# Expert up-projections: the low weight part contracts over 64 rows, with a copy of the high rows of f on the upper partitions

A Trainium2 kernel in raw Bass, reviewed for correctness before it was run.

## The reference

~~~python
import numpy as np
import jax
import jax.numpy as jnp
def _softmax(x, axis=-1):
    return jax.nn.softmax(x, axis=axis)
def _gelu(x):
    return jax.nn.gelu(x, approximate=True)
def _silu(x):
    return jax.nn.silu(x)
def _sigmoid(x):
    return jax.nn.sigmoid(x)
def _layernorm(x, axis=-1, eps=1e-05):
    m = jnp.mean(x, axis=axis, keepdims=True)
    v = jnp.var(x, axis=axis, keepdims=True)
    return (x - m) / jnp.sqrt(v + eps)
def _scatter_add(tgt, idx, src, axis=0):
    return tgt.at[idx].add(src)
def _segment_sum(src, seg, n):
    return jax.ops.segment_sum(src, seg, n)
kernel_name = 'mk_lm_tower_d1_tok_ids256_r4_1c4cf9'
def setup_inputs(seed: int=0):
    np.random.seed(seed)
    _w = jnp.asarray
    def _rec_inputs():
        import jax
        import jax.numpy as jnp
        _rk = jax.random.key(seed)
        x = jax.random.randint(jax.random.fold_in(_rk, 1), (8, 256), 0, 64, jnp.int32)
        return x
    x = _rec_inputs()
    def _L0_tok_setup():
        import jax, jax.numpy as jnp
        import numpy as np
        from jax import lax
        E, H, NL, K, NCH, V = (32, 64, 6, 3, 4, 64)
        B, L = (16, 4096)
        def _causal_conv(x, w, b, dilation):
            k = w.shape[2]
            out = lax.conv_general_dilated(x, w, window_strides=(1,), padding=[((k - 1) * dilation, 0)], rhs_dilation=(dilation,), dimension_numbers=('NCH', 'OIH', 'NCH'))
            return out + b[None, :, None]
        key = jax.random.key(seed)
        ks = jax.random.split(key, 16)
        s_e = 1.0 / np.sqrt(E)
        s_h = 1.0 / np.sqrt(H)
        s_c = 1.0 / np.sqrt(H * K)
        return {'byte_sequence': jax.random.randint(ks[0], (B, L), 0, V, dtype=jnp.int64), 'channel_id': 0, 'byte_embed': jax.random.normal(ks[1], (V, E), jnp.float32), 'channel_embed': jax.random.normal(ks[2], (NCH, E), jnp.float32), 'start_token': jax.random.normal(ks[3], (E,), jnp.float32), 'in_w': jax.random.normal(ks[4], (H, E), jnp.float32) * s_e, 'in_b': jnp.zeros((H,), jnp.float32), 'conv_w': jax.random.normal(ks[5], (NL, H, H, K), jnp.float32) * s_c, 'conv_b': jnp.zeros((NL, H), jnp.float32), 'pw_w': jax.random.normal(ks[6], (NL, H, H), jnp.float32) * s_h, 'pw_b': jnp.zeros((NL, H), jnp.float32), 'out1_w': jax.random.normal(ks[7], (H, H), jnp.float32) * s_h, 'out1_b': jnp.zeros((H,), jnp.float32), 'out2_w': jax.random.normal(ks[8], (V, H), jnp.float32) * s_h, 'out2_b': jnp.zeros((V,), jnp.float32)}
    _L0_tok_all = _L0_tok_setup()
    _L0_tok_in = {k: v for k, v in _L0_tok_all.items() if k in ('byte_embed', 'channel_embed', 'start_token', 'in_w', 'in_b', 'conv_w', 'conv_b', 'pw_w', 'pw_b', 'out1_w', 'out1_b', 'out2_w', 'out2_b')}
    del _L0_tok_all
    def _L0_attn_setup():
        import jax, jax.numpy as jnp
        import numpy as np
        key = jax.random.key(seed)
        k1, k2, k3 = jax.random.split(key, 3)
        b, n_t, n, n_h = (8, 256, 64, 8)
        s = jax.random.normal(k1, (b, n_t, n), dtype=jnp.float32)
        Q = jax.random.normal(k2, (n_h, n, n), dtype=jnp.float32) * 0.02
        E = jax.random.normal(k3, (n_h, n, n), dtype=jnp.float32) * 0.02
        return {'s': s, 'Q': Q, 'E': E}
    _L0_attn_all = _L0_attn_setup()
    _L0_attn_in = {k: v for k, v in _L0_attn_all.items() if k in ('Q', 'E')}
    del _L0_attn_all
    def _L0_ffn_setup():
        import jax, jax.numpy as jnp
        import numpy as np
        B, T, C = (64, 96, 64)
        NH, NKV = (4, 2)
        HD = C // NH
        NREP = NH // NKV
        NE, TOPK = (8, 2)
        HID = int(8 / 3 * C)
        EPS_RMS = 1e-06
        def _rope_tables(t_len):
            inv_freq = 1.0 / 10000.0 ** (np.arange(0, HD, 2, dtype=np.float32) / HD)
            t = np.arange(t_len, dtype=np.float32)
            freqs = np.outer(t, inv_freq)
            emb = np.concatenate([freqs, freqs], axis=-1)
            return (jnp.asarray(np.cos(emb)), jnp.asarray(np.sin(emb)))
        def _rotate_half(x):
            h = x.shape[-1] // 2
            return jnp.concatenate([-x[..., h:], x[..., :h]], axis=-1)
        def _rmsnorm(v, w):
            return v * jax.lax.rsqrt(jnp.mean(v * v, axis=-1, keepdims=True) + EPS_RMS) * w
        key = jax.random.key(seed)
        ks = jax.random.split(key, 10)
        s = lambda k, shape: jax.random.normal(k, shape, jnp.float32) * 0.02
        return {'x': jax.random.normal(ks[0], (B, T, C), jnp.float32), 'ln1_w': jnp.ones((C,), jnp.float32), 'ln2_w': jnp.ones((C,), jnp.float32), 'wq': s(ks[1], (NH * HD, C)), 'wk': s(ks[2], (NKV * HD, C)), 'wv': s(ks[3], (NKV * HD, C)), 'wo': s(ks[4], (C, C)), 'router_w': s(ks[5], (NE, C)), 'w1': s(ks[6], (NE, HID, C)), 'w2': s(ks[7], (NE, C, HID)), 'w3': s(ks[8], (NE, HID, C))}
    _L0_ffn_all = _L0_ffn_setup()
    _L0_ffn_in = {k: v for k, v in _L0_ffn_all.items() if k in ('ln1_w', 'ln2_w', 'wq', 'wk', 'wv', 'wo', 'router_w', 'w1', 'w2', 'w3')}
    del _L0_ffn_all
    return {'x': x, 'L0_tok_byte_embed': _L0_tok_in['byte_embed'], 'L0_tok_channel_embed': _L0_tok_in['channel_embed'], 'L0_tok_start_token': _L0_tok_in['start_token'], 'L0_tok_in_w': _L0_tok_in['in_w'], 'L0_tok_in_b': _L0_tok_in['in_b'], 'L0_tok_conv_w': _L0_tok_in['conv_w'], 'L0_tok_conv_b': _L0_tok_in['conv_b'], 'L0_tok_pw_w': _L0_tok_in['pw_w'], 'L0_tok_pw_b': _L0_tok_in['pw_b'], 'L0_tok_out1_w': _L0_tok_in['out1_w'], 'L0_tok_out1_b': _L0_tok_in['out1_b'], 'L0_tok_out2_w': _L0_tok_in['out2_w'], 'L0_tok_out2_b': _L0_tok_in['out2_b'], 'L0_attn_Q': _L0_attn_in['Q'], 'L0_attn_E': _L0_attn_in['E'], 'L0_ffn_ln1_w': _L0_ffn_in['ln1_w'], 'L0_ffn_ln2_w': _L0_ffn_in['ln2_w'], 'L0_ffn_wq': _L0_ffn_in['wq'], 'L0_ffn_wk': _L0_ffn_in['wk'], 'L0_ffn_wv': _L0_ffn_in['wv'], 'L0_ffn_wo': _L0_ffn_in['wo'], 'L0_ffn_router_w': _L0_ffn_in['router_w'], 'L0_ffn_w1': _L0_ffn_in['w1'], 'L0_ffn_w2': _L0_ffn_in['w2'], 'L0_ffn_w3': _L0_ffn_in['w3']}
def reference(x, L0_tok_byte_embed, L0_tok_channel_embed, L0_tok_start_token, L0_tok_in_w, L0_tok_in_b, L0_tok_conv_w, L0_tok_conv_b, L0_tok_pw_w, L0_tok_pw_b, L0_tok_out1_w, L0_tok_out1_b, L0_tok_out2_w, L0_tok_out2_b, L0_attn_Q, L0_attn_E, L0_ffn_ln1_w, L0_ffn_ln2_w, L0_ffn_wq, L0_ffn_wk, L0_ffn_wv, L0_ffn_wo, L0_ffn_router_w, L0_ffn_w1, L0_ffn_w2, L0_ffn_w3):
    import jax
    import jax.numpy as jnp
    def _L0_tok_ref(byte_sequence, channel_id, byte_embed, channel_embed, start_token, in_w, in_b, conv_w, conv_b, pw_w, pw_b, out1_w, out1_b, out2_w, out2_b):
        import jax, jax.numpy as jnp
        import numpy as np
        from jax import lax
        E, H, NL, K, NCH, V = (32, 64, 6, 3, 4, 64)
        B, L = (16, 4096)
        def _causal_conv(x, w, b, dilation):
            k = w.shape[2]
            out = lax.conv_general_dilated(x, w, window_strides=(1,), padding=[((k - 1) * dilation, 0)], rhs_dilation=(dilation,), dimension_numbers=('NCH', 'OIH', 'NCH'))
            return out + b[None, :, None]
        Bb, Ll = byte_sequence.shape
        emb = byte_embed[byte_sequence]
        start = jnp.broadcast_to(start_token[None, None, :], (Bb, 1, emb.shape[-1]))
        shifted = jnp.concatenate([start, emb[:, :-1]], axis=1)
        xin = shifted + channel_embed[channel_id][None, None, :]
        x = jnp.einsum('ble,he->bhl', xin, in_w) + in_b[None, :, None]
        n_layers = conv_w.shape[0]
        for i in range(n_layers):
            h = jax.nn.gelu(_causal_conv(x, conv_w[i], conv_b[i], 2 ** i), approximate=False)
            h = jax.nn.gelu(jnp.einsum('bhl,oh->bol', h, pw_w[i]) + pw_b[i][None, :, None], approximate=False)
            x = x + h
        h = jax.nn.gelu(jnp.einsum('bhl,oh->bol', x, out1_w) + out1_b[None, :, None], approximate=False)
        logits = jnp.einsum('bhl,oh->bol', h, out2_w) + out2_b[None, :, None]
        logits = jnp.transpose(logits, (0, 2, 1))
        return jax.nn.log_softmax(logits, axis=-1)
    def _L0_attn_ref(s, Q, E):
        import jax, jax.numpy as jnp
        import numpy as np
        n_t = s.shape[1]
        qs = jnp.einsum('bti,hij->bhtj', s, Q)
        Omega = jnp.einsum('bhtj,buj->bhtu', qs, s)
        mask = jnp.tril(jnp.ones((n_t, n_t), dtype=s.dtype))
        Omega = Omega * mask
        es = jnp.einsum('hij,buj->bhui', E, s)
        r = jnp.einsum('bhtu,bhui->bti', Omega, es)
        return r
    def _L0_ffn_ref(x, ln1_w, ln2_w, wq, wk, wv, wo, router_w, w1, w2, w3):
        import jax, jax.numpy as jnp
        import numpy as np
        B, T, C = (64, 96, 64)
        NH, NKV = (4, 2)
        HD = C // NH
        NREP = NH // NKV
        NE, TOPK = (8, 2)
        HID = int(8 / 3 * C)
        EPS_RMS = 1e-06
        def _rope_tables(t_len):
            inv_freq = 1.0 / 10000.0 ** (np.arange(0, HD, 2, dtype=np.float32) / HD)
            t = np.arange(t_len, dtype=np.float32)
            freqs = np.outer(t, inv_freq)
            emb = np.concatenate([freqs, freqs], axis=-1)
            return (jnp.asarray(np.cos(emb)), jnp.asarray(np.sin(emb)))
        def _rotate_half(x):
            h = x.shape[-1] // 2
            return jnp.concatenate([-x[..., h:], x[..., :h]], axis=-1)
        def _rmsnorm(v, w):
            return v * jax.lax.rsqrt(jnp.mean(v * v, axis=-1, keepdims=True) + EPS_RMS) * w
        Bx, Tx, Cx = x.shape
        h = _rmsnorm(x, ln1_w)
        q = (h @ wq.T).reshape(Bx, Tx, NH, HD).transpose(0, 2, 1, 3)
        k = (h @ wk.T).reshape(Bx, Tx, NKV, HD).transpose(0, 2, 1, 3)
        v = (h @ wv.T).reshape(Bx, Tx, NKV, HD).transpose(0, 2, 1, 3)
        cos, sin = _rope_tables(Tx)
        cos, sin = (cos[None, None], sin[None, None])
        q = q * cos + _rotate_half(q) * sin
        k = k * cos + _rotate_half(k) * sin
        k = jnp.repeat(k, NREP, axis=1)
        v = jnp.repeat(v, NREP, axis=1)
        scores = jnp.einsum('bhtd,bhsd->bhts', q, k) / jnp.sqrt(jnp.float32(HD))
        causal = jnp.tril(jnp.ones((Tx, Tx), dtype=bool))
        scores = jnp.where(causal[None, None], scores, jnp.float32(-1e+30))
        att = jax.nn.softmax(scores, axis=-1)
        y = jnp.einsum('bhts,bhsd->bhtd', att, v).transpose(0, 2, 1, 3).reshape(Bx, Tx, Cx)
        x = x + y @ wo.T
        flat = _rmsnorm(x, ln2_w).reshape(-1, Cx)
        probs = jax.nn.softmax(flat @ router_w.T, axis=-1)
        tp, ti = jax.lax.top_k(probs, TOPK)
        tp = tp / (jnp.sum(tp, axis=-1, keepdims=True) + 1e-09)
        weights = jnp.sum(tp[..., None] * jax.nn.one_hot(ti, NE, dtype=flat.dtype), axis=1)
        out = jnp.zeros_like(flat)
        for e in range(NE):
            hh = jax.nn.silu(flat @ w1[e].T) * (flat @ w3[e].T)
            out = out + weights[:, e:e + 1] * (hh @ w2[e].T)
        return x + out.reshape(Bx, Tx, Cx)
    h = _L0_tok_ref(x, 0, L0_tok_byte_embed, L0_tok_channel_embed, L0_tok_start_token, L0_tok_in_w, L0_tok_in_b, L0_tok_conv_w, L0_tok_conv_b, L0_tok_pw_w, L0_tok_pw_b, L0_tok_out1_w, L0_tok_out1_b, L0_tok_out2_w, L0_tok_out2_b)
    h = h + _L0_attn_ref(_layernorm(h, axis=-1), L0_attn_Q, L0_attn_E)
    h = h + _L0_ffn_ref(_layernorm(h, axis=-1), L0_ffn_ln1_w, L0_ffn_ln2_w, L0_ffn_wq, L0_ffn_wk, L0_ffn_wv, L0_ffn_wo, L0_ffn_router_w, L0_ffn_w1, L0_ffn_w2, L0_ffn_w3)
    return h
_drawn_inputs = setup_inputs
def setup_inputs(seed=0):
    import zlib
    import numpy as np
    out = dict(_drawn_inputs(seed))
    spreads = {'L0_tok_in_b': (0.0, 0.1),
     'L0_tok_conv_b': (0.0, 0.1),
     'L0_tok_pw_b': (0.0, 0.1),
     'L0_tok_out1_b': (0.0, 0.1),
     'L0_tok_out2_b': (0.0, 0.1),
     'L0_ffn_ln1_w': (1.0, 0.6),
     'L0_ffn_ln2_w': (1.0, 0.6)}
    factors = {'L0_tok_start_token': 4.532,
     'L0_ffn_wq': 8.0,
     'L0_ffn_wk': 8.0,
     'L0_ffn_wv': 8.0,
     'L0_ffn_wo': 8.0,
     'L0_ffn_router_w': 8.0,
     'L0_ffn_w1': 8.0,
     'L0_ffn_w2': 8.0,
     'L0_ffn_w3': 8.0}
    for name, (base, spread) in spreads.items():
        noise = np.random.default_rng([zlib.crc32(name.encode()), seed]).standard_normal(out[name].shape)
        drawn = base * np.exp(spread * noise) if base else spread * noise
        out[name] = jnp.asarray(drawn.astype(out[name].dtype))
    for name, factor in factors.items():
        out[name] = (out[name] * factor).astype(out[name].dtype)
    return out
~~~

## The kernel before

This version passed the check below.

Parts that the change does not touch are left out, as marked.

~~~python
import concourse.bass as bass
from concourse import mybir
from contextlib import ExitStack
import numpy as np
B, T, C, V, EMB = 8, 256, 64, 64, 32
LAYERS, TAPS, PAD = 6, 3, 64
HEADS = 8
NH, NKV, HD = 4, 2, 16
NE, HID, MAIN = 8, 170, 128
REM = HID - MAIN
PAIRS, TILES, P = 4, 16, 128
RC = 3
CH = NE + RC
ORDER = (8, 0, 1, 2, 9, 3, 4, 5, 10, 6, 7)
PLACE = {j: i for i, j in enumerate(ORDER)}
FREED = (1, 0, 0, 1, 2, 1, 2, 2, 3, 3, 3)
FILLED = (3, 6, 8, 11)
NEG = -1e30
ROW_M = 6 * HD
K_ROWS = ROW_M + 3 * NH
ATT_SCALE, FFN_SCALE, HH_SCALE = 64.0, 16.0, 4.0
def tower(nc, x, tcn_w, tcn_b, out2_b, emb, in_b, attn_q, attn_e, qkv_w, wo_t, ln1, ln2, router,
          w1m, w1r, w3m, w3r, w2m, w2r, cos_t, sin_t, out):
    f32, f16, bf16, i32 = mybir.dt.float32, mybir.dt.float16, mybir.dt.bfloat16, mybir.dt.int32
    ALU = mybir.AluOpType
    ACT = mybir.ActivationFunctionType
    AX = mybir.AxisListType.X
    NBLK = 3 * LAYERS + LAYERS + 2
    ctx = ExitStack()
    with ctx:
        def sb(name, shape, dt=f32):
            return ctx.enter_context(nc.sbuf_tensor(name, shape, dt))
        def sem(name):
            return ctx.enter_context(nc.semaphore(name))
        banks = ctx.enter_context(nc.psum_tensor("bank", [P, 8, 512], f32))
        bank = [banks[:, i, :] for i in range(8)]
        NQ = NBLK - 2
        NW, NX = NQ * C + 2 * P, 4 * (PAD + T)
# ... lines 39 to 66 left out
        L = sb("L", [P, TILES, V])
# ... lines 68 to 85 left out
        RING = 6
# ... lines 87 to 98 left out
        WOH = 2 * C + 2
        NWO = 2 * WOH
        wo_sb = sb("wo_sb", [P, NWO])
        cos4 = sb("cos4", [P, 4, 96])
        sin4 = sb("sin4", [P, 4, 96])
        hTs = sb("hTs", [P, TILES, P], f16)
        rope = sb("rope", [P, 4, 96])
        rot = sb("rot", [P, 4, 96])
        qst = sb("qst", [P, 2, 4, 6, 6, HD], bf16)
        qst_row = qst[:, :, :, :, :, :].rearrange("p a b c d e -> p (a b c d e)")
        selb = qst_row[0:B, 0:4 * P].rearrange("p (a c) -> p a c", c=P)
        idsb = qst_row[0:B, 4 * P:4 * P + T]
        vaug = sb("vaug", [P, TILES, NKV, 32])
        nmx = sb("nmx", [P, TILES, NH])
        nmr = sb("nmr", [P, 2, 2, NH])
        nms = ex[:, 0, :, :].rearrange("p a b -> p (a b)").bitcast(bf16).rearrange("p (x a c) -> p x a c", x=2, a=2)
        pT = qT[:, :, 0:3, :]
        rec = sb("rec", [P, TILES, NH])
        yT = sb("yT", [P, 2, T])
        ym = oT[:, :, :, :].rearrange("p a b c -> p (a b c)").rearrange("p (u a n c) -> p u a n c", u=2, a=2, n=NH)
        cenB = qw[:, 0:2, :].rearrange("p a (b v) -> p (a b) v", v=V)
        sqrB = sb("sqrB", [P, 4, V])
        hrB = qw[:, 2:4, :].rearrange("p a (b v) -> p (a b) v", v=V)
        shlB = sb("shlB", [P, 4, 2, V], f16)
        rw = sb("rw", [P, NE])
        rwh = sb("rwh", [P, 2, NE], f16)
        w1s = sb("w1s", [P, CH, P])
        w3s = qT[:, :, :, :].rearrange("p a b c -> p (a b c)")[:, 0:CH * P].rearrange("p (j c) -> p j c", c=P)
        w1h = sb("w1h", [P, 2, CH, P], f16)
        w3h = sb("w3h", [P, 2, CH, P], f16)
        w2h = sb("w2h", [P, 2, NE, C], f16)
        w2xh = sb("w2xh", [P, 2, NE, C], f16)
        w2in = hTs[:, :, :].rearrange("p a b -> p (a b)").bitcast(f32)
        w2s = w2in[:, 0:NE * C].rearrange("p (e c) -> p e c", c=C)
        w2x = w2in[:, NE * C:2 * NE * C].rearrange("p (e c) -> p e c", c=C)
        x2 = idx[:, :, :].rearrange("p a b -> p (a b)").bitcast(f32).rearrange("p (g c) -> p g c", c=C)
        fTs = onehot[:, :, :].rearrange("p a b -> p (a b)").bitcast(f16).rearrange("p (g c) -> p g c", c=P)
        lg = sb("lg", [P, 4, 4, NE])
        gt = sqr[:, :, :, :].rearrange("p x a (i j) -> p (x a) i j", j=NE)
        lowidx = sb("lowidx", [P, NE, NE])
        gate = sb("gate", [P, TILES, NE])
        sil = qT[:, :, 3, :]
        moe = qst[:, :, :, :, :, :].rearrange("p a b c d e -> p (a b c d e)")[:, 0:4 * 2 * NE * C].bitcast(f32) \
            .rearrange("p (k t e c) -> p k t e c", k=NE // 2, t=4, e=2)
        fin = L
        names = ["ld_tok", "ld_emb", "ld_tcn0", "ld_tcn1", "ld_lns", "ld_attn", "ld_ffn", "ld_w1", "ld_w3", "ld_w2", "stored", "wlow_ready", "high_cast", "lns_ready",
                 "gchain", "consts", "memz", "bd_zero", "ones_ready", "vchain", "embc_ready", "table_ps", "table_ready",
                 "pads_ready", "ids_ready", "ids_ps", "selb_ready", "x0_ready", "onehot_ready", "emb_ps", "x_ready", "conv_ps", "hid_ready", "out_gelu", "pw_ps", "pw_gelu",
                 "out1_ps", "logits_ps", "logits_read", "lsub_ready", "exp_ready", "lsum_ready", "ln_ready",
                 "var_ready", "rstd_ready", "s_ready", "shl0_ready", "shl_ready", "h_ready", "tr32_ps", "tr16_ps",
                 "sTs_ready", "turned_ready", "carried_ps", "M_ps", "M_ready", "q_ps", "q_ready", "om_ps",
                 "om_ready", "seconds_ready", "o_ps", "o_ready", "o_high", "o_low", "e_ps", "h2_ready", "cen2_ready", "var2_ready", "rstd2_ready", "hr_ready", "hsplit_ready", "rq_ready", "v2_ready", "parts0_ready", "copies0_ready", "parts1_ready", "copies1_ready", "trh_ps", "hTs_ready", "qkv_ps", "rope_ready",
                 "parts2_ready", "parts3_ready", "copies3_ready", "v_ready", "split_ready", "stk_ps", "stk_ready", "p1_ps", "max_ready", "nms_ready",
                 "nmT_ps", "nmT_ready", "p2_ps", "exp2_ready", "y_ps", "yT_ready", "wo_ps", "x2_ready", "ym_ready",
                 "ss_ready", "r2_ready", "fs_ready", "fsplit_ready", "trf_ps", "fTs_ready", "rt_ps", "rexp_in",
                 "rexp_ready", "tanh_ready", "eighth_ready", "squared", "gate_ready", "a_ps", "b_ps", "sil_ready", "hh_ready", "w2_ps", "mix_ready",
                 "sum_ps", "added", "odd_mixed", "last_acc", "last_odd", "fin_ready", "wts_ready", "w1cast", "w2_scaled", "w2_cast", "hx_ready", "hi_ready", "lo_ready",
                 "wt_zero_low", "wt_zero_high", "out2_centred", "sq_ready"]
        S = {n: sem(n) for n in names}
        QKV_BANK = (3, 3, 7, 1)
        QUERY_BANK = ((2, 3, 2, 3), (3, 0, 1, 3), (3, 0, 3, 0), (0, 1, 0, 1))
        STACK_B = {(1, 0): 6, (1, 1): 7, (2, 1): 8, (2, 2): 9, (3, 0): 10, (3, 1): 11, (4, 1): 12, (4, 2): 13,
                   (5, 0): 14, (5, 1): 15}
        RMS_SQUARE, RMS_ROWS = {4: 0, 5: 1, 7: 2}, {5: 0, 6: 1, 8: 2}
        GATE_STEPS = ((4, 5, 6, 7), (22, 23, 26, 29), (33, 34, 36, 37))
        ROUTE_BANK = ((1, 0), (1, 0), (2, 256), (2, 288))
        A_BANK, B_BANK, DOWN_BANK, SUM_BANK, LAST_BANK = (0, 4), (3, 5), (6, 1), 2, (0, 7)
        def rank_places(i):
            if i == 0:
                b_, at, n_ = bank[2], 320, 8
            else:
                b_, at, n_ = bank[7], 256, 4
            return (bank[7][:, 0:64 * n_].rearrange("p (a i j) -> p a i j", a=n_, j=NE),
                    b_[:, at:at + 8 * n_].rearrange("p (a e) -> p a e", a=n_),
                    b_[:, at + 8 * n_:at + 9 * n_], b_[:, at + 9 * n_:at + 10 * n_])
        restP = bank[7][:, 296:360].rearrange("p (x a e) -> p x a e", x=2, a=4)
        ROUTES = (slice(0, 2), slice(2, 3), slice(3, 4))
        def stack_bank(g):
            return g % 2 if g < 4 else 1
        block = ctx.enter_context(nc.Block())
        @block.sync
        def _(sp):
            sp.dma_start(ids[:, 1:T], x[:, 0:T - 1]).then_inc(S["ld_tok"], 16)
            sp.dma_start(embp[0:EMB, :], emb[:, :]).then_inc(S["ld_emb"], 16)
            sp.dma_start(embp[EMB:EMB + 1, V:2 * V], in_b[:, :]).then_inc(S["ld_emb"], 16)
            tw = tcn_w.rearrange("c (n o) -> c n o", o=C)
            for lo, hi, s in ((0, TAPS + 1, "ld_tcn0"), (TAPS + 1, NQ, "ld_tcn1")):
                for half in range(2):
                    q = slice(64 * half, 64 * half + 64)
                    sp.dma_start(Wq[q, lo:hi, :], tw[:, lo:hi, :]).then_inc(S[s], 16)
                if lo == 0:
                    for half in range(2):
                        sp.dma_start(bt[64 * half:64 * half + 64, :], tcn_b[:, :]).then_inc(S[s], 16)
            for half in range(2):
                q = slice(64 * half, 64 * half + 64)
                sp.dma_start(Wb[q, :, q], tw[:, NQ:NBLK, :]).then_inc(S["ld_tcn1"], 16)
            sp.dma_start(b2bc[:, :], out2_b[:, :].to_broadcast([P, V])).then_inc(S["ld_tcn1"], 16)
            for half in range(2):
                q = slice(64 * half, 64 * half + 64)
                sp.dma_start(lns[q, 0:1], ln1[:, :]).then_inc(S["ld_lns"], 16)
                sp.dma_start(lns[q, 1:2], ln2[:, :]).then_inc(S["ld_lns"], 16)
            for half in range(2):
                q = slice(64 * half, 64 * half + 64)
                heads = attn_q.rearrange("c (x j m) -> c x j m", x=2, m=C)
                for k in range(2):
                    sp.dma_start(qw[q, :, C * k:C * k + C], heads[:, k, :, :]).then_inc(S["ld_attn"], 16)
            sp.dma_start(ew[:, :, :], attn_e.rearrange("(a two) j i -> (two j) a i", two=2)).then_inc(S["ld_attn"], 16)
            sp.wait_ge(S["memz"], 3)
            for wm, wr, ws, s in ((w1m, w1r, w1s, "ld_w1"), (w3m, w3r, w3s, "ld_w3")):
                for half in range(2):
                    q = slice(64 * half, 64 * half + 64)
                    sp.dma_start(ws[q, 0:NE, :], wm[:, :, :]).then_inc(S[s], 16)
                    sp.dma_start(ws[q, NE:CH - 1, 0:RC * REM],
                                 wr[:, 0:2 * RC, :].rearrange("c (k j) r -> c k (j r)", j=RC)).then_inc(S[s], 16)
                    sp.dma_start(ws[q, CH - 1, 0:2 * REM],
                                 wr[:, 2 * RC:NE, :].rearrange("c j r -> c (j r)")).then_inc(S[s], 16)
            sp.dma_start(w2s[:, :, :], w2m[:, :, :]).then_inc(S["ld_w2"], 16)
            for j in range(RC):
                sp.dma_start(w2x[REM * j:REM * j + REM, j:NE:RC, :], w2r[:, j:NE:RC, :]).then_inc(S["ld_w2"], 16)
            for half in range(2):
                q = slice(64 * half, 64 * half + 64)
                sp.dma_start(qkvw[q, :], qkv_w[:, :]).then_inc(S["ld_ffn"], 16)
                sp.dma_start(rw[q, :], router[:, :]).then_inc(S["ld_ffn"], 16)
                tt = cos_t.rearrange("(a p) c -> p a c", a=2)
                sp.dma_start(cos4[:, 2 * half:2 * half + 2, :], tt).then_inc(S["ld_ffn"], 16)
                tt = sin_t.rearrange("(a p) c -> p a c", a=2)
                sp.dma_start(sin4[:, 2 * half:2 * half + 2, :], tt).then_inc(S["ld_ffn"], 16)
            sp.wait_ge(S["bd_zero"], 3)
            for n_ in range(NH):
                c0 = WOH * (n_ // 2) + C * (n_ % 2)
                sp.dma_start(wo_sb[32 * n_:32 * n_ + HD, c0:c0 + C],
                             wo_t[HD * n_:HD * n_ + HD, :]).then_inc(S["ld_ffn"], 16)
            ov = out.rearrange("(hf p) (tt q) c -> q p hf tt c", hf=2, tt=2)
            for i in range(2 * PAIRS):
                sp.wait_ge(S["fin_ready"], i + 1)
                sp.dma_start(ov[:, i // 2, i % 2, :, :], fin[:, 2 * i:2 * i + 2, :]).then_inc(S["stored"], 16)
            sp.wait_ge(S["stored"], 16 * 2 * PAIRS)
        @block.gpsimd
        def _(pool):
            n = [0]
            def link(ins):
                n[0] += 1
                ins.then_inc(S["gchain"], 1)
                pool.wait_ge(S["gchain"], n[0])
            made = [0]
            def const(ins):
                made[0] += 1
                ins.then_inc(S["consts"], 1)
                pool.wait_ge(S["consts"], made[0])
            nc.gpsimd.iota(vcol_i[0:64, :], [[0, 1]], base=0, channel_multiplier=1).then_inc(S["bd_zero"], 1)
            link(nc.gpsimd.iota(vcol_i[64:P, :], [[0, 1]], base=0, channel_multiplier=1))
            pool.wait_ge(S["bd_zero"], 1)
            const(nc.gpsimd.tensor_copy(vcol[:, :], vcol_i[:, :]))
            link(nc.gpsimd.memset(selb[:, :, :], 0.0))
            for half in range(2):
                q = slice(64 * half, 64 * half + 64)
                nc.gpsimd.affine_select(out=selb[:, :, q], in_=selb[:, :, q], compare_op=ALU.not_equal, fill=1.0,
                                        base=-4 * half, pattern=[[-1, PAIRS], [0, 64]], channel_multiplier=1) \
                    .then_inc(S["selb_ready"], 1)
            pool.wait_ge(S["selb_ready"], 2)
            pool.wait_ge(S["embc_ready"], 1)
            nc.gpsimd.memset(w1s[:, NE:CH, :], 0.0).then_inc(S["memz"], 1)
            nc.gpsimd.memset(w3s[:, NE:CH, :], 0.0).then_inc(S["memz"], 1)
            nc.gpsimd.memset(w2x[:, :, :], 0.0).then_inc(S["memz"], 1)
            pool.wait_ge(S["memz"], 3)
            nc.gpsimd.memset(Wb[64:P, :, 0:64], 0.0).then_inc(S["wt_zero_low"], 1)
            pool.wait_ge(S["wt_zero_low"], 1)
            link(nc.gpsimd.memset(wo_sb[:, :], 0.0))
            for half in range(2):
# ... lines 268 to 363 left out
            def low_part(u):
                n_, i = u // CH, u % CH
                pool.wait_ge(S["hi_ready"], u + 1)
                if n_:
                    pool.wait_ge(S["w2_ps"], 16 * (n_ - 1) + 4 * FREED[i] + 4)
                halves = (slice(0, 512),) if u < PAIRS * CH - 1 else (slice(0, 256), slice(256, 512))
                for j, c in enumerate(halves):
                    nc.gpsimd.tensor_tensor(hhx[:, i, 1, c], hh[:, u % RING, c], hhx[:, i, 0, c],
# ... lines 372 to 392 left out
            def pair_parts(p):
                def step(ins):
                    if p == 2:
                        link(ins)
                    else:
                        made_parts[p] += 1
                        ins.then_inc(S["parts1_ready" if p == 1 else "parts3_ready"], 1)
                        pool.wait_ge(S["parts1_ready" if p == 1 else "parts3_ready"], made_parts[p])
                if p < 2:
                    pool.wait_ge(S["v_ready"], p + 1)
# ... lines 403 to 496 left out
        def _(act):
# ... lines 498 to 581 left out
            def q_out(p, a):
                act.wait_ge(S["q_ps"], 4 * p + a + 1)
                if p == 0 and a == 0:
                    act.wait_ge(S["wlow_ready"], 2)
                if p >= 2:
                    act.wait_ge(S["o_ps"], 4 * (p - 1))
# ... lines 588 to 662 left out
            def probs(b, u):
# ... lines 664 to 666 left out
                nc.scalar.activation(pT[:, b % 2, u, :], bank[5 + (3 * b + u) % 2][:, :],
                                     ACT.Exp).then_inc(S["exp2_ready"], 1)
            def y_rows(b):
                act.wait_ge(S["y_ps"], b + 1)
# ... lines 671 to 673 left out
            def f_rows(p, b_):
                act.wait_ge(S["trf_ps"], p + 1)
                nc.scalar.copy(fTs[:, 4 * p:4 * p + 4, :].rearrange("p a b -> p (a b)"),
                               bank[b_][:, 0:256].bitcast(f16)).then_inc(S["fTs_ready"], 1)
            def router_tanh(i):
                l_ = lg[:, ROUTES[i], :, :]
# ... lines 680 to 688 left out
            def pair_rows(p):
                act.wait_ge(S["qkv_ps"], p + 1)
                if p == 3:
                    act.wait_ge(S["v2_ready"], 1)
# ... lines 693 to 708 left out
            def max_out(b):
# ... lines 710 to 712 left out
                for odd in range(2):
                    r = nc.scalar.mul(qkT[ROW_M:K_ROWS, 2 * b:2 * b + 2, odd:NH:2, :], src,
                                      headsel[ROW_M:K_ROWS, 2 + odd:3 + odd])
                r.then_inc(S["nmT_ready"], 1)
            h_rows(2)
            second_copies()
# ... lines 719 to 754 left out
            def high_part(u):
                n_, i = u // CH, u % CH
                act.wait_ge(S["hh_ready"], u + 1)
                if n_:
                    act.wait_ge(S["w2_ps"], 16 * (n_ - 1) + 4 * FREED[i] + 4)
                nc.scalar.copy(hhx[:, i, 0, :], hh[:, u % RING, :]).then_inc(S["hi_ready"], 1)
            def square_sums(p):
                act.wait_ge(S["x2_ready"], 2 * p + 2)
                for g in range(4 * p, 4 * p + 4):
                    nc.scalar.activation(cenA[:, :], x2[:, g, :], ACT.Square, accum_out=stat[:, 5, g:g + 1]) \
                        .then_inc(S["sq_ready"], 1)
                    act.wait_ge(S["sq_ready"], g - 4 * p + 1)
            for u in range(PAIRS * CH):
                if u == 14:
# ... lines 769 to 784 left out
                if u == 33:
                    router_squares(2)
                act.wait_ge(S["a_ps"], u + 1)
                if u >= 2:
                    act.wait_ge(S["hh_ready"], u - 1)
                nc.scalar.activation(sil[:, u % 2, :], bank[A_BANK[u % 2]][:, :], ACT.Silu,
                                     scale=1.0 / FFN_SCALE).then_inc(S["sil_ready"], 1)
                if u:
                    high_part(u - 1)
            high_part(PAIRS * CH - 1)
        @block.vector
        def _(dve):
# ... lines 797 to 801 left out
            V_ = nc.vector
# ... lines 803 to 819 left out
            for p in range(PAIRS):
                dve.wait_ge(S["ids_ps"], p + 1)
                V_.tensor_scalar(onehot[:, p, 1:T], bank[6 + p // 2][:, T * (p % 2) + 1:T * (p % 2) + T], vcol[:, 0:1],
                                 None, ALU.is_equal).then_inc(S["onehot_ready"], 1)
            V_.memset(Wb[0:64, :, 64:P], 0.0).then_inc(S["wt_zero_high"], 1)
            def residual(l, s):
                dve.wait_ge(S["pw_gelu"], 2 * l + s + 1)
# ... lines 827 to 835 left out
            def split16(hi, lo, src, scale, scratch):
                link(V_.tensor_scalar(scratch, src, scale, None, ALU.mult))
                link(V_.tensor_copy(hi, scratch))
                link(V_.tensor_tensor(lo, scratch, hi, ALU.subtract))
            def low(hi_, lo_, src, scale):
                return V_.scalar_tensor_tensor(lo_, src, scale, hi_, ALU.mult, ALU.subtract)
            def attention_low():
# ... lines 843 to 846 left out
            def up_low(i):
                dve.wait_ge(S["lns_ready"], 1)
                dve.wait_ge(S["high_cast"], 3 + i)
                dst, src = ((w1h, w1s), (w3h, w3s))[i]
                low(dst[:, 0, :, :], dst[:, 1, :, :], src[:, :, :], lns[:, 1:2]).then_inc(S["wlow_ready"], 1)
                dve.wait_ge(S["wlow_ready"], i + 1)
            def down_low():
                for i, (dst, src) in enumerate(((w2h, w2s), (w2xh, w2x))):
# ... lines 855 to 862 left out
            def centred_out2():
                dve.wait_ge(S["ld_tcn1"], 80)
                dve.wait_ge(S["wt_zero_low"], 1)
                dve.wait_ge(S["wt_zero_high"], 1)
                w_ = Wb[:, 1, :].rearrange("p (hf v) -> p hf v", v=V)
                link(V_.tensor_reduce(stat[:, 15, 0:2], w_, AX, ALU.add))
                link(V_.tensor_reduce(stat[:, 15, 2:3], b2bc[:, :], AX, ALU.add))
                V_.scalar_tensor_tensor(w_, stat[:, 15, 0:2].unsqueeze(2).to_broadcast([P, 2, V]), -1.0 / V, w_,
                                        ALU.mult, ALU.add).then_inc(S["out2_centred"], 1)
                V_.scalar_tensor_tensor(b2bc[:, :], stat[:, 15, 2:3].to_broadcast([P, V]), -1.0 / V, b2bc[:, :],
                                        ALU.mult, ALU.add).then_inc(S["out2_centred"], 1)
            residual(0, 0)
            residual(0, 1)
# ... lines 876 to 944 left out
            def second_bases(p):
# ... lines 946 to 952 left out
                V_.tensor_scalar(stat[:, 12, g4], stat[:, 10, g4], 1.0 / V, 1e-6, ALU.mult, ALU.add) \
                    .then_inc(S["var2_ready"], 1)
            def second_rows(p):
                g4 = slice(4 * p, 4 * p + 4)
                dve.wait_ge(S["rstd2_ready"], p + 1)
# ... lines 958 to 965 left out
            def rotary_products(p):
                dve.wait_ge(S["qkv_ps"], p + 1)
                qk = qkv_rows(p)[1]
                for d in range(2):
# ... lines 970 to 991 left out
            def exact_parts_end():
# ... lines 993 to 999 left out
                dve.wait_ge(S["split_ready"], 2)
            dve.wait_ge(S["out2_centred"], 2)
            last_residual(0)
            last_residual(1)
# ... lines 1004 to 1059 left out
            def third_max(b, u):
                dve.wait_ge(S["p1_ps"], 3 * b + u + 1)
                g, h0, nh = (2 * b, 0, 4) if u == 0 else (2 * b + 1, 2 * (u - 1), 2)
                V_.tensor_reduce(nmx[:, g, h0:h0 + nh],
                                 bank[4 - (3 * b + u) % 2][:, :].rearrange("p (n s) -> p n s", n=nh),
                                 AX, ALU.max, negate=True).then_inc(S["max_ready"], 1)
            def max_split(b):
                dve.wait_ge(S["max_ready"], 3 * b + 3)
                src, r_ = nmx[:, 2 * b:2 * b + 2, :], nmr[:, b % 2, :, :]
                d_ = nms[:, b % 2, :, ROW_M:K_ROWS].rearrange("p a (n k) -> p a n k", k=3)
# ... lines 1070 to 1093 left out
            def rms_mean(p, at):
                g4 = slice(4 * p, 4 * p + 4)
                if at == 5:
                    dve.wait_ge(S["sq_ready"], 4)
                V_.tensor_scalar(stat[:, 7, g4], stat[:, at, g4], 1.0 / C, 1e-6, ALU.mult, ALU.add) \
                    .then_inc(S["ss_ready"], 1)
# ... lines 1100 to 1108 left out
            def router_rows(p, b_):
                dve.wait_ge(S["trf_ps"], p + 1)
                V_.tensor_copy(fTs[:, 4 * p:4 * p + 4, :].rearrange("p a b -> p (a b)"),
                               bank[b_][:, 0:256].bitcast(f16)).then_inc(S["fTs_ready"], 1)
            def router_in(p):
                g4 = slice(4 * p, 4 * p + 4)
# ... lines 1115 to 1261 left out
            for u in range(PAIRS * CH):
                n_, i = u // CH, u % CH
                if u == PAIRS * CH - 1:
                    last_odd()
                dve.wait_ge(S["sil_ready"], u + 1)
                dve.wait_ge(S["b_ps"], u + 1)
                if u >= RING:
                    dve.wait_ge(S["lo_ready"], u - RING + 1)
                V_.scalar_tensor_tensor(hh[:, u % RING, :], bank[B_BANK[u % 2]][:, :], HH_SCALE / FFN_SCALE,
                                        sil[:, u % 2, :], ALU.mult, ALU.mult).then_inc(S["hh_ready"], 1)
                if u == 2:
                    shares(B - 1, (0,))
# ... lines 1274 to 1323 left out
        def _(pe):
            def mm(out_, l_, r_, a, z, skip=False):
                return nc.tensor.matmul(out_, l_, r_, start=a, stop=z, skip_group_check=skip)
            pads = Xp[:, :, 0:PAD].bitcast(bf16)
# ... lines 1328 to 1343 left out
            for p in range(PAIRS):
                pe.wait_ge(S["onehot_ready"], p + 1)
                mm(bank[p][:, 1:T], table[:, :], onehot[:, p, 1:T], True, True).then_inc(S["emb_ps"], 1)
            lo_, hi_ = slice(0, 64), slice(64, P)
            def conv(l, s):
# ... lines 1349 to 1368 left out
            def out1(p):
                pe.wait_ge(S["x_ready"], 2 * (LAYERS - 1) + p + 1)
                if p == 0:
                    pe.wait_ge(S["wt_zero_low"], 1)
                    pe.wait_ge(S["wt_zero_high"], 1)
                mm(bank[p][:, 0:T], Wb[:, 0, :], Xp[:, p, PAD:PAD + T], True, True) \
                    .then_inc(S["out1_ps"], 1)
            def logits(p):
                pe.wait_ge(S["out_gelu"], p + 1)
                if p == 0:
                    pe.wait_ge(S["out2_centred"], 1)
                for tt in range(2):
                    r = mm(bank[4 + p][:, P * tt:P * tt + P], hid1[:, p, P * tt:P * tt + P], Wb[:, 1, :],
# ... lines 1382 to 1405 left out
            def prep(p):
# ... lines 1407 to 1417 left out
                r.then_inc(S["tr32_ps"], 1)
                pe.wait_ge(S["shl_ready" if p else "shl0_ready"], max(p, 1))
                for a in range(4):
                    r = nc.tensor.transpose(bank[1][:, 64 * a:64 * a + 64].bitcast(f16),
# ... lines 1422 to 1476 left out
            def carried(g, phase):
# ... lines 1478 to 1484 left out
                else:
                    pe.wait_ge(S["carried_ps"], 6 * (g // 2) + (6 if g % 2 else 2))
                for x, rows_ in enumerate((lo_, hi_)):
                    cc = (1 - x, x)[phase]
# ... lines 1489 to 1529 left out
            def qkv(p):
# ... lines 1531 to 1533 left out
                for a in range(4):
                    for w in range(2):
                        r = mm(bank[QKV_BANK[p]][:, P * a:P * a + P], hTs[:, 4 * p + a, :], qkvh[:, w, :],
                               w == 0, w == 1)
                r.then_inc(S["qkv_ps"], 1)
            def stack(g):
                p = g // 4
# ... lines 1541 to 1553 left out
                else:
                    pe.wait_ge(S["stk_ready"], g - 1 if g < 4 else g)
                if g == 8:
                    pe.wait_ge(S["rq_ready"], 2)
# ... lines 1558 to 1562 left out
            def scores_for_max(b, u):
                pe.wait_ge(S["stk_ready"], 2 * b + (1 if u == 0 else 2))
                U = 3 * b + u
                if U == 0:
# ... lines 1567 to 1570 left out
                if U >= 2:
                    pe.wait_ge(S["max_ready"], U - 1)
                o = bank[4 - U % 2]
                if u == 0:
# ... lines 1575 to 1585 left out
            def max_rows(b):
                pe.wait_ge(S["nms_ready"], b + 1)
                if b:
                    pe.wait_ge(S["nmT_ready"], b)
                if b == 0:
                    pe.wait_ge(S["stk_ready"], 3)
# ... lines 1592 to 1595 left out
            def scores_shifted(b, u):
                pe.wait_ge(S["nmT_ready"], b + 1)
                U = 3 * b + u
                if U == 0:
# ... lines 1600 to 1603 left out
                if U >= 2:
                    pe.wait_ge(S["exp2_ready"], U - 1)
                o = bank[5 + U % 2]
                if u < 2:
# ... lines 1608 to 1620 left out
            def values(b):
                pe.wait_ge(S["exp2_ready"], 3 * b + 3)
                if b < 4:
                    pe.wait_ge(S["v_ready"], b // 2 + 1)
# ... lines 1625 to 1638 left out
            def out_rows(b):
                pe.wait_ge(S["yT_ready"], b + 1)
                if b:
                    pe.wait_ge(S["ym_ready"], 2 * b)
                else:
                    pe.wait_ge(S["h2_ready"], PAIRS)
                    pe.wait_ge(S["ld_ffn"], 12 * 16)
                for a in range(2):
                    for rows_, c0, b_ in ((lo_, 0, 2), (hi_, WOH, 7)):
                        r = mm(bank[b_][:, WOH * a:WOH * a + WOH], yT[rows_, b % 2, P * a:P * a + P],
                               wo_sb[rows_, c0:c0 + WOH], True, True)
                r.then_inc(S["wo_ps"], 1)
            def f_transposed(p, b_):
# ... lines 1652 to 1656 left out
                elif p == 2:
                    pe.wait_ge(S["gate_ready"], 1)
                else:
                    pe.wait_ge(S["rexp_in"], 3)
                    pe.wait_ge(S["fin_ready"], 2)
# ... lines 1662 to 1665 left out
            def routed(p, b_):
                pe.wait_ge(S["fTs_ready"], p + 1)
                c_ = ROUTE_BANK[p][1]
                for a in range(4):
                    for w in range(2):
                        r = mm(bank[b_][:, c_ + NE * a:c_ + NE * a + NE], fTs[:, 4 * p + a, :], rwh[:, w, :], w == 0,
                               w == 1)
                r.then_inc(S["rt_ps"], 1)
# ... lines 1674 to 1773 left out
            def down(n_, k, t_):
# ... lines 1775 to 1778 left out
                if v >= 2:
                    pe.wait_ge(S["added" if k % 2 else "mix_ready"], v // 2)
                if v == 0:
                    pe.wait_ge(S["exp2_ready"], 3 * B)
                if v == 1:
                    pe.wait_ge(S["rexp_in"], 2)
# ... lines 1785 to 1790 left out
                for j, es in groups.items():
                    o = b_[:, P * t_ + C * (es[0] % 2):P * t_ + C * (es[-1] % 2) + C]
                    for n, (x_, w_) in enumerate(parts):
                        mm(o, hhx[:, PLACE[NE + j], x_, c],
                           w2xh[:, w_, es[0]:es[-1] + 1, :].rearrange("p e c -> p (e c)"), n == 0, False)
                    for e in es:
                        o = b_[:, P * t_ + C * (e % 2):P * t_ + C * (e % 2) + C]
                        for n, (x_, w_) in enumerate(parts):
                            r = mm(o, hhx[:, PLACE[e], x_, c], w2h[:, w_, e, :], False, e == es[-1] and n == 2)
                r.then_inc(S["w2_ps"], 1)
            def last_high():
                pe.wait_ge(S["hi_ready"], PAIRS * CH)
                pe.wait_ge(S["sil_ready"], PAIRS * CH)
                pe.wait_ge(S["gate_ready"], len(ROUTES))
                for t_ in range(4):
                    c, o = slice(P * t_, P * t_ + P), bank[LAST_BANK[t_ // 2]][:, P * t_:P * t_ + P]
                    for w_ in range(2):
                        mm(o, hhx[:, PLACE[NE + 2], 0, c], w2xh[:, w_, NE - 2:NE, :].rearrange("p e c -> p (e c)"),
                           t_ % 2 == 0 and w_ == 0, False)
                        for e in range(2):
                            mm(o[:, C * e:C * e + C], hhx[:, PLACE[NE - 2 + e], 0, c], w2h[:, w_, NE - 2 + e, :], False,
                               False)
            def last_low(t_):
                pe.wait_ge(S["lo_ready"], PAIRS * CH + t_ // 2)
                c, o = slice(P * t_, P * t_ + P), bank[LAST_BANK[t_ // 2]][:, P * t_:P * t_ + P]
                mm(o, hhx[:, PLACE[NE + 2], 1, c], w2xh[:, 0, NE - 2:NE, :].rearrange("p e c -> p (e c)"), False, False)
                for e in range(2):
                    r = mm(o[:, C * e:C * e + C], hhx[:, PLACE[NE - 2 + e], 1, c], w2h[:, 0, NE - 2 + e, :], False,
                           t_ % 2 == 1 and e == 1)
                r.then_inc(S["w2_ps"], 1)
            def sum_up(n_, k):
                if n_ < 2 and k == 0:
                    pe.wait_ge(S["rexp_in"], 3 + n_)
                if n_ and k == 0:
                    pe.wait_ge(S["fin_ready"], 2 * n_)
                pe.wait_ge(S["added"], 2 * n_ + k // 2 + 1)
                for e in range(2):
                    r = mm(bank[SUM_BANK][:, 0:4 * C].rearrange("p (t c) -> p t c", c=C), identf[:, :],
                           moe[:, k, :, e, :],
                           k == 0 and e == 0, k == 2 and e == 1)
                r.then_inc(S["sum_ps"], 1)
            for u in range(PAIRS * CH):
                n_, i = u // CH, u % CH
                rhs = fTs[:, 4 * n_:4 * n_ + 4, :].rearrange("p a b -> p (a b)")
                if i == 0:
                    pe.wait_ge(S["fTs_ready"], n_ + 1)
                for w_, banks_, read, done in ((w1h, A_BANK, "sil_ready", "a_ps"), (w3h, B_BANK, "hh_ready", "b_ps")):
                    if u == 0:
                        pe.wait_ge(S["wlow_ready"], 2)
                        pe.wait_ge(S["nmT_ready" if w_ is w1h else "max_ready"], B if w_ is w1h else 3 * B)
                    if u == 1 and w_ is w3h:
                        pe.wait_ge(S["exp2_ready"], 3 * B - 1)
                    if u >= 2:
                        pe.wait_ge(S[read], u - 1)
                    for w in range(2):
                        r = mm(bank[banks_[u % 2]][:, :], w_[:, w, ORDER[i], :], rhs, w == 0, w == 1)
                    r.then_inc(S[done], 1)
                if u == 0:
                    values(B - 1)
                if u == 1:
                    out_rows(B - 1)
                if u == 10:
                    f_transposed(2, SUM_BANK)
                if u == 12:
                    routed(2, SUM_BANK)
                if u == 22:
                    f_transposed(3, SUM_BANK)
                if u == 24:
                    routed(3, SUM_BANK)
                if n_ and i in (0, 1):
                    down(n_ - 1, 2, 2 * i)
                    down(n_ - 1, 2, 2 * i + 1)
                if n_ and i in (3, 4):
                    down(n_ - 1, 3, 2 * i - 6)
                    down(n_ - 1, 3, 2 * i - 5)
                if n_ and i == 5:
                    sum_up(n_ - 1, 0)
                if n_ and i == 8:
                    sum_up(n_ - 1, 2)
                if i == 5:
                    down(n_, 0, 0)
                    down(n_, 0, 1)
                if i == 6:
                    down(n_, 0, 2)
                    down(n_, 0, 3)
                if i == 8:
                    down(n_, 1, 0)
                    down(n_, 1, 1)
                if i == 9:
                    down(n_, 1, 2)
# ... lines 1881 to 1889 left out
def kernel(**inputs):
# ... lines 1891 to 1909 left out
    cos_t = (_np.tile(_np.cos(ang), (1, NH + NKV)) * scale).astype(_np.float32)
    sin_t = (_np.tile(_np.sin(ang) * sign, (1, NH + NKV)) * scale).astype(_np.float32)
# ... lines 1912 to 1923 left out
    }
    nc = _bacc.Bacc("TRN2", target_bir_lowering=False, num_devices=1)
    arrays, args = {}, []
    for name, v in arrs.items():
        v = _np.ascontiguousarray(v)
        arrays[f"in_{name}_dram"] = v
        args.append(nc.dram_tensor(f"in_{name}_dram", v.shape, _mybir.dt.from_np(v.dtype), kind="ExternalInput").ap())
    args.append(nc.dram_tensor("out_0_dram", (B, T, C), _mybir.dt.float32, kind="ExternalOutput").ap())
# ... lines 1932 to 1935 left out
~~~

## The change

The two up-projections of each expert chunk multiply split f16 weights by split f16 activations. The low weight part now meets only the high activation rows, which drops the negligible low-by-low product. The 64-row matmul for `w1h` uses partitions 0 to 63. The one for `w3h` uses partitions 64 to 127, so the two can share the PE array. To supply the upper rows, the sync queue copies `fTs[0:64]` into the upper half of the dead `hTs` buffer, named `fTd`, one pair at a time, and PE waits on a new semaphore `fTd_ready`.

~~~diff
--- before.py
+++ after.py
@@ -132,8 +132,9 @@
         w2s = w2in[:, 0:NE * C].rearrange("p (e c) -> p e c", c=C)
         w2x = w2in[:, NE * C:2 * NE * C].rearrange("p (e c) -> p e c", c=C)
         x2 = idx[:, :, :].rearrange("p a b -> p (a b)").bitcast(f32).rearrange("p (g c) -> p g c", c=C)
         fTs = onehot[:, :, :].rearrange("p a b -> p (a b)").bitcast(f16).rearrange("p (g c) -> p g c", c=P)
+        fTd = hTs
         lg = sb("lg", [P, 4, 4, NE])
         gt = sqr[:, :, :, :].rearrange("p x a (i j) -> p (x a) i j", j=NE)
         lowidx = sb("lowidx", [P, NE, NE])
         gate = sb("gate", [P, TILES, NE])
@@ -152,9 +153,9 @@
                  "nmT_ps", "nmT_ready", "p2_ps", "exp2_ready", "y_ps", "yT_ready", "wo_ps", "x2_ready", "ym_ready",
                  "ss_ready", "r2_ready", "fs_ready", "fsplit_ready", "trf_ps", "fTs_ready", "rt_ps", "rexp_in",
                  "rexp_ready", "tanh_ready", "eighth_ready", "squared", "gate_ready", "a_ps", "b_ps", "sil_ready", "hh_ready", "w2_ps", "mix_ready",
                  "sum_ps", "added", "odd_mixed", "last_acc", "last_odd", "fin_ready", "wts_ready", "w1cast", "w2_scaled", "w2_cast", "hx_ready", "hi_ready", "lo_ready",
-                 "wt_zero_low", "wt_zero_high", "out2_centred", "sq_ready"]
+                 "wt_zero_low", "wt_zero_high", "out2_centred", "sq_ready", "fTd_ready"]
         S = {n: sem(n) for n in names}
         QKV_BANK = (3, 3, 7, 1)
         QUERY_BANK = ((2, 3, 2, 3), (3, 0, 1, 3), (3, 0, 3, 0), (0, 1, 0, 1))
         STACK_B = {(1, 0): 6, (1, 1): 7, (2, 1): 8, (2, 2): 9, (3, 0): 10, (3, 1): 11, (4, 1): 12, (4, 2): 13,
@@ -228,9 +229,17 @@
                 c0 = WOH * (n_ // 2) + C * (n_ % 2)
                 sp.dma_start(wo_sb[32 * n_:32 * n_ + HD, c0:c0 + C],
                              wo_t[HD * n_:HD * n_ + HD, :]).then_inc(S["ld_ffn"], 16)
             ov = out.rearrange("(hf p) (tt q) c -> q p hf tt c", hf=2, tt=2)
+            def second_f_rows(p):
+                sp.wait_ge(S["fTs_ready"], p + 1)
+                sp.dma_start(fTd[64:P, 4 * p:4 * p + 4, :], fTs[0:64, 4 * p:4 * p + 4, :]).then_inc(S["fTd_ready"], 16)
+            sp.wait_ge(S["qkv_ps"], PAIRS)
+            for p in range(PAIRS - 1):
+                second_f_rows(p)
             for i in range(2 * PAIRS):
+                if i == 2:
+                    second_f_rows(PAIRS - 1)
                 sp.wait_ge(S["fin_ready"], i + 1)
                 sp.dma_start(ov[:, i // 2, i % 2, :, :], fin[:, 2 * i:2 * i + 2, :]).then_inc(S["stored"], 16)
             sp.wait_ge(S["stored"], 16 * 2 * PAIRS)
         @block.gpsimd
@@ -1833,19 +1842,27 @@
                 n_, i = u // CH, u % CH
                 rhs = fTs[:, 4 * n_:4 * n_ + 4, :].rearrange("p a b -> p (a b)")
                 if i == 0:
                     pe.wait_ge(S["fTs_ready"], n_ + 1)
-                for w_, banks_, read, done in ((w1h, A_BANK, "sil_ready", "a_ps"), (w3h, B_BANK, "hh_ready", "b_ps")):
-                    if u == 0:
-                        pe.wait_ge(S["wlow_ready"], 2)
-                        pe.wait_ge(S["nmT_ready" if w_ is w1h else "max_ready"], B if w_ is w1h else 3 * B)
-                    if u == 1 and w_ is w3h:
-                        pe.wait_ge(S["exp2_ready"], 3 * B - 1)
-                    if u >= 2:
-                        pe.wait_ge(S[read], u - 1)
-                    for w in range(2):
-                        r = mm(bank[banks_[u % 2]][:, :], w_[:, w, ORDER[i], :], rhs, w == 0, w == 1)
-                    r.then_inc(S[done], 1)
+                    pe.wait_ge(S["fTd_ready"], 16 * (n_ + 1))
+                high_rows = fTs[lo_, 4 * n_:4 * n_ + 4, :].rearrange("p a b -> p (a b)")
+                second_rows = fTd[hi_, 4 * n_:4 * n_ + 4, :].rearrange("p a b -> p (a b)")
+                a_, b_ = bank[A_BANK[u % 2]][:, :], bank[B_BANK[u % 2]][:, :]
+                if u == 0:
+                    pe.wait_ge(S["wlow_ready"], 2)
+                    pe.wait_ge(S["nmT_ready"], B)
+                if u >= 2:
+                    pe.wait_ge(S["sil_ready"], u - 1)
+                mm(a_, w1h[:, 0, ORDER[i], :], rhs, True, False, True)
+                mm(a_, w1h[lo_, 1, ORDER[i], :], high_rows, False, True, True).then_inc(S["a_ps"], 1)
+                if u == 0:
+                    pe.wait_ge(S["max_ready"], 3 * B)
+                if u == 1:
+                    pe.wait_ge(S["exp2_ready"], 3 * B - 1)
+                if u >= 2:
+                    pe.wait_ge(S["hh_ready"], u - 1)
+                mm(b_, w3h[hi_, 1, ORDER[i], :], second_rows, True, False, True)
+                mm(b_, w3h[:, 0, ORDER[i], :], rhs, False, True, True).then_inc(S["b_ps"], 1)
                 if u == 0:
                     values(B - 1)
                 if u == 1:
                     out_rows(B - 1)
~~~

## The check

The check is the build for the chip, then a run in the instruction-level simulator with its race detector on. The run must end, and the outputs must be finite and agree with the reference within bounds. The ways it can end:

A. it passes
B. a data race: two accesses to the same memory (SBUF, PSUM or DRAM) that nothing orders, a PSUM bank conflict among them
C. a semaphore race: a wait that different increments can meet, or an increment or clear that is not ordered with a wait and can change what the wait sees
D. deadlock or hang: instructions wait on each other for ever, whether the build finds the cycle, the simulator stops, or the run times out
E. NaN or inf turns up in an output or on the way
F. wrong values: finite, but they differ from the reference by more than the check allows
G. a read of memory that was never written or still holds another tile's data, or an access out of bounds
H. the build refuses the kernel: no space, an operand or instruction that the hardware rules do not allow, or a check of the builder such as low-precision accumulation
I. the chip stops the program with an error

## The review, before the run

**Semaphore `fTd_ready`.** This is the riskiest place. Four DMAs, one per pair, each add 16 to it from the sync queue. PE waits `pe.wait_ge(S["fTd_ready"], 16 * (n_ + 1))` at u = 0, 11, 22 and 33.

- SP issues copies 0, 1 and 2 in `for p in range(PAIRS - 1): second_f_rows(p)`. Between them it waits only on `fTs_ready`, never on an earlier copy.
- In the main loop `f_transposed` appears only for pairs 2 (u = 10) and 3 (u = 22), so pairs 0 and 1 are transposed before it. Copies 0 and 1 can then both be in flight when PE reaches its wait for 16.
- That wait can be met by copy 0, by copy 1, or by a mix of both. The Trainium skill's DMA page says completion is not FIFO per issuing engine, and that two in-flight DMAs sharing a semaphore can let such a wait pass early.
- The wait for 32 at u = 11 has the same trouble. `f_transposed(2)` is issued at u = 10, so copy 2 can be in flight too, and any two of three copies give 32.
- The wait for 48 at u = 22 is sound. Copy 3 needs `f_transposed(3)`, which PE issues after that wait. The wait for 64 is the total.

The DMA waits visible in the old code are all totals: `ld_ffn` at 12*16 of 12 DMAs, `ld_tcn1` at 80 of 5, and `stored` at 16 * 2 * PAIRS. The loads are split over `ld_tcn0`/`ld_tcn1` and `ld_w1`/`ld_w3`/`ld_w2`. Nothing shown relies on a partial count of concurrent DMAs, so the passing version is no evidence that such a wait is accepted.

**Buffer `hTs` used as `fTd`.** Its visible aliases are `w2s` and `w2x`, the weight staging, which come before the h rows. The visible reader is `qkv`, which increments `qkv_ps` once per pair. `sp.wait_ge(S["qkv_ps"], PAIRS)` therefore orders the overwrite after all four. A hidden later reader is possible but unlikely.

**Source `fTs`.** SP waits `fTs_ready` at p + 1 before each copy, the same count PE uses in `routed`. Any later overwrite would have to follow PE's use of pair p, which already waits for the copy.

**Deadlock.**
- After the `qkv_ps` wait, copies 0 to 2 need only `fTs_ready` 1 to 3, and the third comes after u = 10, before PE's wait for 48.
- Copy 3 sits at output trip i = 2, after `fin_ready` 2. `f_transposed(3)` itself waits for `fin_ready` 2, which follows the `sum_up` calls at u = 16 and 19.
- At i = 2 SP waits for `fTs_ready` 4 before `fin_ready` 3, and PE needs 64 only at u = 33. There is no cycle.

**PSUM.**
- A uses banks 0/4 and B uses banks 3/5, as before.
- `sil_ready` u-1, `hh_ready` u-1, `nmT_ready`, `max_ready` and the u = 1 `exp2_ready` wait still precede the first write to the bank concerned.
- The two 64-row matmuls write different banks, so adjacent row tiles do not collide.
- In B the 64-row matmul starts the group. It writes all 128 output partitions and all 512 columns, so the full matmul accumulates correctly.

**Operands and build.** `w3h[hi_]` and `fTd[hi_]` both start at partition 64, and both `w1h[lo_]` and `fTs[lo_]` at 0. All are f16. `out_rows` already uses the same half-partition form. One added semaphore makes about 138.

**Layout and numerics.** `up_low` writes the low weights to index 1 over all 128 partitions, and both halves of `w1s` and `w3s` hold the same rows. The dropped low-by-low term is about 2^-22 relative, provided rows 0 to 63 of `fTs` hold the high part, as the names say.

**Uninitialised reads.** The four copies cover all 16 tiles of `fTd[64:P]`.

The place that deserves the least trust is PE's `fTd_ready` wait at n_ = 0 and n_ = 1. No line orders copy 1 after copy 0's completion, or copy 2 after copy 1's. The check passes only if the detector treats DMAs of one queue as completing in order.

A 30%, B 8%, C 53%, D 2%, E 1%, F 3%, G 1%, H 1%, I 1%

Forecast: C

## The result

The version failed with a semaphore race.

~~~text
SemaphoreRace: PE (I-4281) waits for semaphore $237 fTd_ready >= 16, which can be met by SP (I-105) (incremented it to 16) and also by SP (I-107) (incremented it to 32): on hardware the wait may pass after either.
~~~

## The repair

A later version passed the same check. Against the failing version:

~~~diff
--- before.py
+++ after.py
@@ -227,18 +227,19 @@
             sp.wait_ge(S["bd_zero"], 3)
             for n_ in range(NH):
                 c0 = WOH * (n_ // 2) + C * (n_ % 2)
                 sp.dma_start(wo_sb[32 * n_:32 * n_ + HD, c0:c0 + C],
                              wo_t[HD * n_:HD * n_ + HD, :]).then_inc(S["ld_ffn"], 16)
             ov = out.rearrange("(hf p) (tt q) c -> q p hf tt c", hf=2, tt=2)
             def second_f_rows(p):
                 sp.wait_ge(S["fTs_ready"], p + 1)
                 sp.dma_start(fTd[64:P, 4 * p:4 * p + 4, :], fTs[0:64, 4 * p:4 * p + 4, :]).then_inc(S["fTd_ready"], 16)
+                sp.wait_ge(S["fTd_ready"], 16 * (p + 1))
             sp.wait_ge(S["qkv_ps"], PAIRS)
             for p in range(PAIRS - 1):
                 second_f_rows(p)
             for i in range(2 * PAIRS):
                 if i == 2:
                     second_f_rows(PAIRS - 1)
                 sp.wait_ge(S["fin_ready"], i + 1)
                 sp.dma_start(ov[:, i // 2, i % 2, :, :], fin[:, 2 * i:2 * i + 2, :]).then_inc(S["stored"], 16)
             sp.wait_ge(S["stored"], 16 * 2 * PAIRS)
~~~

## Why

The fault is in how the copies share `fTd_ready`. `second_f_rows` contains one wait and one DMA: `sp.wait_ge(S["fTs_ready"], p + 1)`, then a copy ending in `.then_inc(S["fTd_ready"], 16)`. The loop `for p in range(PAIRS - 1):` runs it for pairs 0, 1 and 2. SP waits for rows of `fTs` to be written, and never for an earlier copy to land.

PE waits at the start of each pair with `pe.wait_ge(S["fTd_ready"], 16 * (n_ + 1))`, that is for 16, 32, 48 and 64 at u = 0, 11, 22 and 33. The wait for 16 is meant to say that copy 0 has landed.

In the lines of the main loop that are shown, `f_transposed` and `routed` are called only for pair 2 (u = 10 and 12) and pair 3 (u = 22 and 24). The call of `routed` for pair 1, which itself waits for `fTs_ready` 2, then comes before the loop. Nothing PE does at or after the wait at u = 0 is therefore needed to release copy 1. Copies 0 and 1 can both be in flight, and nothing orders their completions.

The tool names that pair. PE's wait for `fTd_ready >= 16` can be met by SP (I-105), which took the count to 16, and by SP (I-107), which took it to 32. These are copies 0 and 1, the first two increments of the semaphore. The gap of one between their numbers fits the `fTs_ready` wait that stands between them.

By the same reading the wait for 32 at u = 11 looks exposed as well. Copy 2 needs the transposes issued at u = 10, and nothing shown makes it wait for copy 1; where the third `fTs_ready` is raised is among the lines left out. The message names one race, and this second one was not tested on its own.

The wait for 48 was already ordered. Copy 3 needs the fourth `fTs_ready`, which needs `f_transposed(3, SUM_BANK)`. In code order PE issues that after its own wait for 48 at u = 22.

The repair is one line after the DMA: `sp.wait_ge(S["fTd_ready"], 16 * (p + 1))`. SP now issues copy p + 1 only after all the increments of copies 0 to p have arrived. When SP itself waits for 16, only copy 0 has been issued. When it waits for 32, copies 0 and 1 are the only contributors.

PE may still arrive late and find 32 where it asked for 16. That is now harmless, because 32 can only be reached after copy 0 has landed. The line puts a real order between the increments, so it cures the fault and does not merely silence the check.

Only the waits after copies 0 and 1 can add an order that was missing. The wait after copy 2 repeats an order that PE's wait for 48 already gives, and the one after copy 3 has no later copy to hold back. A version with the wait for p < 2 alone was not run.

Nothing else in the change was altered. The split into 64-row matmuls, the reuse of `hTs` as `fTd`, the bank waits and the dropped low-by-low product all stand in the version that passed. The evidence does not show by how much the copies overlapped, or whether any stale row was read in the failing run.

## On a chip

Yes, it could do harm: the Trainium skill's page "DMA: Bandwidth & Descriptors" says each participating SDMA engine posts its own +1, and that two DMAs in flight on one semaphore were seen on trn2 to let such a wait pass before the first had fully landed. PE would then multiply `w3h[hi_]` by rows of `fTd` that still hold the old `hTs` data, giving wrong values without an error. Whether the timing of this kernel ever reaches that point is not run; PE may come to u = 0 long after copy 0 has landed.

## The review in hindsight

The review forecast the right letter and named the right wait. The deciding step was reading what SP does between the copies: "Between them it waits only on `fTs_ready`, never on an earlier copy." It then located the calls of `f_transposed` in the main loop, which showed that copies 0 and 1 can both be released before PE's wait for 16. It separated the waits it took to be exposed, for 16 and 32, from the sound waits for 48 and 64, and that explains why the repair's wait can matter only for the first two copies. The run confirmed the one for 16.

It also checked whether the passing version already relied on a partial count of concurrent DMAs, and found only totals in the lines shown. That stopped the earlier pass from serving as evidence of safety. What it left open was whether the detector takes DMAs of one queue as ordered, and it kept 30% on a pass for that. The skill page it cited already denies that order on the chip; how the checker treats it was settled only by the run. The run showed no step of the review to be wrong.

## What to carry to other kernels

When several DMAs add to one semaphore and a consumer waits for a partial count, find the line that keeps the next DMA from being issued until the earlier ones have landed. Issue order on one queue does not supply it. A wait for the total of all DMAs that can have been issued by then is not open to this fault; a wait for 16 out of a possible 32 needs some such order, for instance a wait on the issuing engine between the copies, or else a semaphore per copy in flight. Check each partial wait separately, since a later one may be ordered through another chain, as the wait for 48 was here.
